# A change to a kernel

A Trainium2 kernel in Tile for eight cores. Each change is traced through the code before it is run; then its result is given, and at the end why.

## The inputs

From the reference program:

~~~python
kernel_name = 'mk_conv_attn_hybrid_d2_conv_nchw512_r2_1d8b85'
~~~

The reference program's inputs, by name, type and shape, before any split over the cores:

~~~text
x: bfloat16 [8, 256, 32, 32]
L0_conv_gn_w: bfloat16 [256]
L0_conv_gn_b: bfloat16 [256]
L0_conv_w_qkv: bfloat16 [768, 256]
L0_conv_b_qkv: bfloat16 [768]
L0_conv_w_proj: bfloat16 [256, 256]
L0_conv_b_proj: bfloat16 [256]
L1_attn_Wqk: bfloat16 [256, 512]
L1_attn_bqk: bfloat16 [512]
L1_attn_lepe_w: bfloat16 [256, 1, 3]
L1_attn_lepe_b: bfloat16 [256]
L1_ffn_fc1_w: bfloat16 [1024, 256]
L1_ffn_fc1_b: bfloat16 [1024]
L1_ffn_fc2_w: bfloat16 [128, 1024]
L1_ffn_fc2_b: bfloat16 [128]
~~~

## The kernel

This version passes the check below.

~~~python
import contextlib
import math
import numpy as np
import ml_dtypes
from concourse import bass, mybir
from concourse.libnrt import (
    TRN2_NUM_CORES_PER_NODE,
    PhysicalAddress,
    get_dma_mask_from_physical,
    logical_to_physical_core_id,
)
BF = mybir.dt.bfloat16
F32 = mybir.dt.float32
ACT = mybir.ActivationFunctionType
ALU = mybir.AluOpType
AX = mybir.AxisListType
def input_shard_spec():
    return {"x": (("core_a", "core_b", "hbm"), None, None, None)}
def _consts():
    p = np.arange(128)
    parts = {}
    parts["ident"] = np.eye(128)
    parts["gn"] = (p[:, None] // 8 == p[None, :] // 8) / 8.0
    c = np.eye(256) - 1.0 / 256
    parts["cen"] = np.concatenate([c[:128], c[128:]], axis=1)
    n, m = 128, 256
    pos = np.linspace(0.0, 1.0, m, dtype=np.float32) * np.float32(n - 1)
    i0 = np.clip(np.floor(pos).astype(np.int32), 0, n - 2)
    w = pos - i0
    g = np.zeros((m, n))
    ch = np.arange(m)
    for cp in range(m):
        g[cp, i0[cp]] += 0.5 * (1 - w[cp])
        g[cp, i0[cp] + 1] += 0.5 * w[cp]
    parts["g"] = np.concatenate([g[:128], g[128:]], axis=1)
    ll = 1.0 * (ch[:, None] // 2 == p[None, :])
    parts["ll"] = np.concatenate([ll[:128], ll[128:]], axis=1)
    parts["e"] = 0.5 * (ch[None, :] // 2 == p[:, None])
    parts["pair"] = -0.25 * (p[:, None] // 2 == p[None, :] // 2)
    parts["mask"] = 1.0 * (p[:, None] // 32 == p[None, :] // 32)
    parts["e4"] = 1.0 * ((p[:, None] == p[None, :] // 32))
    rot = np.zeros((128, 128))
    for d in range(128):
        if d % 32 < 16:
            rot[d, d + 16] = -1.0
        else:
            rot[d, d - 16] = 1.0
    parts["rot"] = rot
    parts["rott"] = rot.T
    inv = 1.0 / 10000.0 ** (np.arange(0, 32, 2) / 32.0)
    t = np.arange(1024)
    ang = t[:, None] * inv[None, :]
    parts["cosc"] = np.cos(ang).T[p % 16]
    parts["sinc"] = np.sin(ang).T[p % 16]
    parts["cost"] = np.cos(ang).reshape(8, 128, 16).transpose(1, 0, 2).reshape(128, 128)
    parts["sint"] = np.sin(ang).reshape(8, 128, 16).transpose(1, 0, 2).reshape(128, 128)
    parts = {k: parts[k] for k in ["ident", "gn", "mask", "e4"] + [k for k in parts if k not in ("ident", "gn", "mask", "e4")]}
    off = 0
    cols = {}
    for k, v in parts.items():
        cols[k] = (off, v.shape[1])
        off += v.shape[1]
    arr = np.concatenate([v.astype(np.float32) for v in parts.values()], axis=1)
    return np.ascontiguousarray(arr.astype(ml_dtypes.bfloat16)), cols
def kernel(tc, ins, outs):
    nc = tc.nc
    out = outs[0]
    arr, cols = _consts()
    cdram = nc.inline_tensor(arr, name="hyb_consts")
    scale = 1.0 / math.sqrt(32.0)
    with (
        tc.sbuf_pool(name="const", bufs=1) as cp,
        tc.sbuf_pool(name="big", bufs=1) as bp,
        tc.sbuf_pool(name="work", bufs=2) as wp,
    ):
        stages = contextlib.ExitStack()
        def banks(name):
            stages.close()
            pp = stages.enter_context(tc.psum_pool(name=name, bufs=1))
            return lambda nm, tag="b": pp.tile([128, 512], F32, name=nm, tag=tag, bufs=7 if tag == "b" else 1)
        ps = banks("ps0")
        res = bp.tile([128, 2, 2, 512], BF, name="res")
        obuf = bp.tile([128, 2, 8, 2, 512], BF, name="obuf")
        EN = mybir.EngineType
        xs = bp.tile([128, 2, 1024], BF, name="xs", tag="sh_xs")
        xin = ins["x"][0].rearrange("(m p) h w -> p m (h w)", p=128)
        cst = cp.tile([128, arr.shape[1]], BF, name="cst")
        wq = bp.tile([128, 6, 256], BF, name="wq")
        st = cp.tile([16, 128], BF, name="st")
        two = lambda k: ins[k].rearrange("(a b) -> a b", b=128)
        bqkv = ins["L0_conv_b_qkv"].rearrange("(g h w) -> g h w", g=2, w=96)
        st3 = st[:].rearrange("r (h w) -> r h w", w=32)
        early = cols["cen"][0]
        nc.sync.dma_start(out=xs[:, 0, :], in_=xin[:, 0, :])
        nc.scalar.dma_start(out=xs[:, 1, :], in_=xin[:, 1, :])
        nc.sync.dma_start(out=cst[:, :early], in_=cdram[:, :early])
        nc.scalar.dma_start(out=st[0:2, :], in_=two("L0_conv_gn_w"))
        nc.sync.dma_start(out=wq[:], in_=ins["L0_conv_w_qkv"].rearrange("(b p) c -> p b c", p=128))
        nc.scalar.dma_start(out=st[2:4, :], in_=two("L0_conv_gn_b"))
        nc.scalar.preload_act_table_set("natural_log_exp_and_others")
        for g in range(2):
            nc.gpsimd.dma_start(out=st3[4 + g:5 + g], in_=bqkv[g:g + 1, :, 0:32])
            nc.gpsimd.dma_start(out=st3[6 + g:7 + g], in_=bqkv[g:g + 1, :, 32:64])
        bv = cp.tile([128, 256], BF, name="bv")
        nc.vector.memset(bv[:], 0.0)
        nc.gpsimd.dma_start(
            out=bv[0:1, :].rearrange("p (h w) -> p h w", w=32),
            in_=ins["L0_conv_b_qkv"].rearrange("(o h w) -> o h w", o=1, w=96)[:, :, 64:96],
        )
        nc.sync.dma_start(out=st[8:10, :], in_=two("L0_conv_b_proj"))
        nc.sync.dma_start(out=st[10:12, :], in_=two("L1_attn_lepe_b"))
        nc.sync.dma_start(out=st[12:13, :], in_=two("L1_ffn_fc2_b"))
        ones = cp.tile([128, 512], BF, name="ones")
        nc.vector.memset(ones[:], 1.0)
        onem = cp.tile([128, 128], BF, name="onem")
        nc.vector.memset(onem[:], 1.0 / 256)
        onek = cp.tile([128, 128], BF, name="onek")
        nc.vector.memset(onek[:], 1.0 / 1024)
        epsc = cp.tile([128, 3], F32, name="epsc")
        nc.vector.memset(epsc[:, 0:2], 1e-5)
        nc.vector.memset(epsc[:, 2:3], 1e-6)
        bk = cp.tile([128, 512], BF, name="bk")
        nc.vector.memset(bk[:], 0.0)
        def C(name, a=0, b=None):
            o, n = cols[name]
            return cst[:, o + a:o + (n if b is None else b)]
        ident = C("ident")
        mm = nc.tensor.matmul
        def evac(eng, out, in_):
            (nc.scalar.copy if eng is nc.scalar else eng.tensor_copy)(out=out, in_=in_)
        order = contextlib.ExitStack()
        order.enter_context(tc.manual_schedule(engines={EN.PE, EN.Activation, EN.DVE}))
        def warm_up(n):
            for _ in range(n):
                mm(warm, lhsT=ones[:, 0:128], rhs=ones[:], start=True, stop=True)
        warm = ps("warm", "w")[:]
        warm_up(9)
        gnf = cp.tile([128, 128], F32, name="gnf")
        nc.scalar.copy(out=gnf[:], in_=C("gn"))
        wT = bp.tile([128, 2, 3, 256], BF, name="wT")
        for k in range(2):
            for g in range(2):
                wtp = ps("wtp")
                for b in range(3):
                    mm(wtp[:, b * 128:(b + 1) * 128], lhsT=wq[:, 3 * g + b, k * 128:(k + 1) * 128], rhs=ident, start=True, stop=True)
                nc.scalar.copy(out=wT[:, k, :, g * 128:(g + 1) * 128].rearrange("p j (h w) -> p j h w", w=32), in_=wtp[:, 0:384].rearrange("p (h j w) -> p j h w", j=3, w=32))
        s6 = wp.tile([128, 2, 2, 6], F32, name="s6", bufs=1)
        mv = wp.tile([128, 2, 2], F32, name="mv", bufs=1)
        for m in range(2):
            for h in range(2):
                nc.vector.bn_stats(out=s6[:, m, h, :], in_=xs[:, m, h * 512:(h + 1) * 512])
            nc.vector.bn_aggr(out=mv[:, m, :], in_=s6[:, m, :, :].rearrange("p a b -> p (a b)"))
            nc.vector.scalar_tensor_tensor(out=mv[:, m, 1:2], in0=mv[:, m, 0:1], scalar=mv[:, m, 0:1], in1=mv[:, m, 1:2], op0=ALU.mult, op1=ALU.add)
        gp, cps = ps("gp"), ps("cps")
        mm(gp[:, 0:4], lhsT=gnf[:], rhs=mv[:].rearrange("p a b -> p (a b)"), start=True, stop=True)
        mm(cps[:, 0:13], lhsT=st[0:13, :], rhs=ident[0:13, 0:13], start=True, stop=True)
        gs = wp.tile([128, 2, 2], F32, name="gs", bufs=1)
        gv = wp.tile([128, 2], F32, name="gv", bufs=1)
        col = cp.tile([128, 24], F32, name="col")
        gA = wp.tile([128, 2], F32, name="gA", bufs=1)
        gB = wp.tile([128, 2], F32, name="gB", bufs=1)
        nc.vector.tensor_copy(out=gs[:].rearrange("p a b -> p (a b)"), in_=gp[:, 0:4])
        nc.vector.tensor_mul(out=gv[:], in0=gs[:, :, 0], in1=gs[:, :, 0])
        nc.vector.tensor_sub(out=gv[:], in0=gs[:, :, 1], in1=gv[:])
        nc.scalar.activation(out=gv[:], in_=gv[:], func=ACT.Ln, bias=epsc[:, 0:1])
        nc.scalar.activation(out=gv[:], in_=gv[:], func=ACT.Exp, scale=-0.5)
        nc.vector.tensor_copy(out=col[:, 0:13], in_=cps[:, 0:13])
        nc.vector.tensor_mul(out=gA[:], in0=gv[:], in1=col[:, 0:2])
        nc.vector.tensor_mul(out=gB[:], in0=gs[:, :, 0], in1=gA[:])
        nc.vector.tensor_sub(out=gB[:], in0=col[:, 2:4], in1=gB[:])
        xn = bp.tile([128, 2, 1024], BF, name="xn", tag="sh_xn")
        for m in range(2):
            nc.vector.tensor_scalar(out=xn[:, m, :], in0=xs[:, m, :], scalar1=gA[:, m:m + 1], scalar2=gB[:, m:m + 1], op0=ALU.mult, op1=ALU.add)
        warm_up(10)
        wpj = bp.tile([128, 2, 256], BF, name="wpj")
        wqk = bp.tile([128, 2, 512], BF, name="wqk")
        f1 = bp.tile([128, 8, 256], BF, name="f1", tag="sh_f1")
        f2 = bp.tile([128, 1024], BF, name="f2")
        lw = cp.tile([2, 384], BF, name="lw")
        st2 = cp.tile([8, 128], BF, name="st2")
        nc.sync.dma_start(out=cst[:, early:], in_=cdram[:, early:])
        nc.sync.dma_start(out=wpj[:], in_=ins["L0_conv_w_proj"].rearrange("(b p) c -> p b c", p=128))
        nc.sync.dma_start(out=f1[:], in_=ins["L1_ffn_fc1_w"].rearrange("(b p) c -> p b c", p=128))
        nc.sync.dma_start(out=f2[:], in_=ins["L1_ffn_fc2_w"][:, :])
        nc.sync.dma_start(out=lw[:], in_=ins["L1_attn_lepe_w"].rearrange("(a b) o k -> a (b o k)", a=2))
        nc.sync.dma_start(out=st2[:], in_=two("L1_ffn_fc1_b"))
        nc.sync.dma_start(out=bk[0:1, :], in_=ins["L1_attn_bqk"].rearrange("(o c) -> o c", o=1))
        nc.sync.dma_start(out=wqk[:], in_=ins["L1_attn_Wqk"].rearrange("(b p) c -> p b c", p=128))
        xb = bp.tile([128, 2, 1024], BF, name="xb")
        xbl = bp.tile([128, 2, 1024], BF, name="xbl")
        qk = bp.tile([128, 2, 2, 1024], BF, name="qk", tag="sh_qk")
        kz = [bp.tile([128, 4, 1024], BF, name="kz", tag="sh_kz%d" % g) for g in range(2)]
        for g in range(2):
            nc.gpsimd.memset(kz[g][:], 0.0)
        vt = bp.tile([128, 8, 256], BF, name="vt", tag="sh_vt")
        fac = cp.tile([128, 2], F32, name="fac")
        flag = cp.tile([4, 2], BF, name="flag")
        H = [slice(0, 512), slice(512, 1024)]
        def proj(p, j, g, h):
            for k in range(2):
                mm(p, lhsT=wT[:, k, j, g * 128:(g + 1) * 128], rhs=xn[:, k, H[h]], start=(k == 0), stop=(k == 1))
        def proj_evac(eng, p, j, g, sl):
            bias = col[:, 4 + 2 * j + g:5 + 2 * j + g]
            if eng is nc.scalar:
                nc.scalar.activation(out=qk[:, j, g, sl], in_=p, func=ACT.Identity, bias=bias)
            else:
                nc.vector.tensor_scalar(out=qk[:, j, g, sl], in0=p, scalar1=bias, scalar2=scale if j == 0 else 1.0, op0=ALU.add, op1=ALU.mult)
        def proj_v(tt, p=None):
            p = psa("pv", tt % 2) if p is None else p
            for t in range(2):
                sl = p[:, t * 256:(t + 1) * 256]
                tok = (tt * 2 + t) * 128
                for k in range(2):
                    mm(sl, lhsT=xn[:, k, tok:tok + 128], rhs=wT[:, k, 2, :], start=(k == 0), stop=False)
                mm(sl, lhsT=ones[:, 0:128], rhs=bv[:], start=False, stop=True)
            return p
        def proj_v_evac(tt, p):
            nc.scalar.copy(out=vt[:, tt * 2:tt * 2 + 2, :], in_=p[:].rearrange("p (t c) -> p t c", c=256))
        class Bound:
            def __init__(self, g):
                self.g = g
            def squares(self):
                self.x2 = []
                for j in range(2):
                    x2 = wp.tile([128, 1024], BF, name="x2", tag="sq")
                    if self.g == 0:
                        nc.scalar.activation(out=x2[:], in_=qk[:, j, self.g, :], func=ACT.Square)
                    else:
                        nc.vector.tensor_mul(out=x2[:], in0=qk[:, j, self.g, :], in1=qk[:, j, self.g, :])
                    self.x2.append(x2)
            def norms(self):
                self.p = p = psa("nn", 0) if self.g == 0 else ps("nn")
                for j in range(2):
                    for b in range(8):
                        mm(p[:, (j * 8 + b) * 4:(j * 8 + b) * 4 + 4], lhsT=self.x2[j][:, b * 128:(b + 1) * 128], rhs=C("mask")[:, 0:128:32], start=True, stop=True)
            def max1(self):
                self.n8 = wp.tile([128, 2, 4], BF, name="n8")
                nc.vector.tensor_reduce(out=self.n8[:], in_=self.p[:, 0:64].rearrange("p (j b h) -> p j h b", j=2, b=8), axis=AX.X, op=ALU.max)
            def turn(self):
                for j in range(2):
                    mm(self.p[0:4, 64 + j * 128:64 + (j + 1) * 128], lhsT=self.n8[:, j, :], rhs=ident, start=True, stop=True)
            def max2(self):
                g = self.g
                n2 = wp.tile([4, 4], F32, name="n2")
                self.f4 = wp.tile([4, 1], BF, name="f4")
                nc.vector.tensor_reduce(out=n2[:, 0:2], in_=self.p[0:4, 64:320].rearrange("p (j t) -> p j t", j=2), axis=AX.X, op=ALU.max)
                nc.vector.tensor_scalar(out=n2[:, 2:3], in0=n2[:, 0:1], scalar1=n2[:, 1:2], scalar2=4096.0 / 6084.0, op0=ALU.mult, op1=ALU.mult)
                nc.vector.tensor_scalar(out=n2[:, 3:4], in0=n2[:, 2:3], scalar1=4096.0, scalar2=1.0, op0=ALU.max, op1=ALU.mult)
                nc.vector.reciprocal(out=n2[:, 3:4], in_=n2[:, 3:4])
                nc.vector.tensor_scalar(out=self.f4[:], in0=n2[:, 3:4], scalar1=4096.0, scalar2=1.0, op0=ALU.mult, op1=ALU.mult)
                nc.vector.tensor_scalar(out=flag[:, g:g + 1], in0=n2[:, 2:3], scalar1=4096.0, scalar2=1.0, op0=ALU.is_gt, op1=ALU.mult)
            def spread(self):
                mm(self.p[:, 400:401], lhsT=C("e4")[0:4, :], rhs=self.f4[:], start=True, stop=True)
            def apply(self):
                g = self.g
                nc.vector.tensor_copy(out=fac[:, g:g + 1], in_=self.p[:, 400:401])
                for sl in (slice(0, 256), slice(256, 1024)) if g == 0 else (slice(0, 1024),):
                    for hh in range(4):
                        r = slice(32 * hh, 32 * hh + 32)
                        nc.vector.tensor_scalar(out=kz[g][r, hh, sl], in0=qk[r, 1, g, sl], scalar1=fac[r, g:g + 1], scalar2=1.0, op0=ALU.mult, op1=ALU.mult)
        a_sb = bp.tile([128, 2, 1024], BF, name="a_sb")
        def scores(ksrc, g, js, hh):
            s = ps("sc")
            r = slice(32 * hh, 32 * hh + 32)
            for h in range(2):
                mm(s[:, H[h]], lhsT=ksrc[r, js], rhs=qk[r, 0, g, H[h]], start=True, stop=True)
            return s
        def scores_z(g, js, hh):
            s = ps("sc")
            for h in range(2):
                mm(s[:, H[h]], lhsT=kz[g][:, hh, js], rhs=qk[:, 0, g, H[h]], start=True, stop=True)
            return s
        def blk():
            e4 = wp.tile([128, 4, 1024], BF, name="e4", bufs=3)
            z4 = wp.tile([128, 4], F32, name="z4", bufs=4)
            rz = wp.tile([128, 4], F32, name="rz", bufs=4)
            return e4, z4, rz
        def expo(b, hh, s, bias=None, accum=False):
            kw = {}
            if bias is not None:
                kw["bias"] = bias
            if accum:
                kw["accum_out"] = b[1][:, hh:hh + 1]
            nc.scalar.activation(out=b[0][:, hh, :], in_=s[:], func=ACT.Exp, **kw)
        def row_max(nm, hh, s):
            nc.vector.tensor_reduce(out=nm[:, hh:hh + 1], in_=s[:], axis=AX.X, op=ALU.max, negate=True)
        def tree(b):
            h1 = wp.tile([128, 4, 512], BF, name="h1", tag="w4", bufs=3)
            nc.vector.tensor_add(out=h1[:], in0=b[0][:, :, 0:512], in1=b[0][:, :, 512:1024])
            nc.vector.tensor_add(out=h1[:, :, 0:256], in0=h1[:, :, 0:256], in1=h1[:, :, 256:512])
            nc.vector.tensor_add(out=h1[:, :, 0:128], in0=h1[:, :, 0:128], in1=h1[:, :, 128:256])
            nc.vector.tensor_reduce(out=b[1][:], in_=h1[:, :, 0:128], axis=AX.X, op=ALU.add)
        def norm_v(b, g, js):
            nc.vector.reciprocal(out=b[2][:], in_=b[1][:])
            vn = wp.tile([128, 4, 32], BF, name="vn", bufs=4)
            nc.vector.tensor_tensor(out=vn[:], in0=vt[:, js, g * 128:(g + 1) * 128].rearrange("p o (h w) -> p (o h) w", w=32), in1=b[2][:].unsqueeze(2).to_broadcast([128, 4, 32]), op=ALU.mult)
            return vn
        def weigh(pa, b, vn, first, last):
            for h in range(2):
                for hh in range(4):
                    mm(pa[h][32 * hh:32 * hh + 32, :], lhsT=vn[:, hh, :], rhs=b[0][:, hh, H[h]], start=first, stop=last, tile_position=(0, 32 * hh), skip_group_check=True)
        wpT = bp.tile([128, 2, 512], BF, name="wpT")
        f1t = bp.tile([128, 2, 1024], BF, name="f1t", tag="sh_f1t")
        f1e = bp.tile([128, 1024], BF, name="f1e")
        w2t = bp.tile([128, 8, 128], BF, name="w2t")
        dg = cp.tile([128, 3, 2, 128], BF, name="dg")
        gb = cp.tile([128, 8], F32, name="gb")
        xbc = bp.tile([128, 2, 1024], BF, name="xbc")
        flagi = cp.tile([1, 1], mybir.dt.int32, name="flagi")
        def prep_x():
            for m in range(2):
                nc.gpsimd.tensor_scalar(out=xb[:, m, :], in0=xs[:, m, :], scalar1=col[:, 8 + m:9 + m], scalar2=1.0, op0=ALU.add, op1=ALU.mult)
            for m in range(2):
                nc.gpsimd.tensor_scalar(out=xbl[:, m, :], in0=xb[:, m, :], scalar1=col[:, 10 + m:11 + m], scalar2=1.0, op0=ALU.add, op1=ALU.mult)
        def prep_small():
            p = ps("smp")
            lw3 = lw[:].rearrange("a (b k) -> a b k", k=3)
            for j in range(3):
                mm(p[:, 2 * j:2 + 2 * j], lhsT=lw3[:, :, j], rhs=ident[0:2, 0:2], start=True, stop=True)
            mm(p[:, 8:16], lhsT=st2[:], rhs=ident[0:8, 0:8], start=True, stop=True)
            mm(p[0:1, 600:602], lhsT=ones[0:4, 0:1], rhs=flag[:], start=True, stop=True)
            yield
            nc.vector.tensor_copy(out=col[:, 13:19], in_=p[:, 0:6])
            nc.vector.tensor_copy(out=gb[:], in_=p[:, 8:16])
            fl = wp.tile([1, 1], F32, name="fl", bufs=1)
            nc.vector.tensor_reduce(out=fl[:], in_=p[0:1, 600:602], axis=AX.X, op=ALU.add)
            nc.vector.tensor_copy(out=flagi[:], in_=fl[:])
            for j in range(3):
                for m in range(2):
                    nc.gpsimd.tensor_scalar(out=dg[:, j, m, :], in0=ident, scalar1=col[:, 13 + 2 * j + m:14 + 2 * j + m], scalar2=1.0, op0=ALU.mult, op1=ALU.mult)
        def prep_wp(k):
            p = ps("wpp")
            for kk in range(2):
                mm(p[:, 512:768], lhsT=wpj[:, kk, k * 128:(k + 1) * 128], rhs=C("cen", kk * 256, kk * 256 + 256), start=(kk == 0), stop=(kk == 1))
            for kk in range(2):
                mm(p[:, kk * 128:(kk + 1) * 128], lhsT=wpj[:, kk, k * 128:(k + 1) * 128], rhs=ident, start=True, stop=True)
            yield
            nc.vector.tensor_copy(out=wpT[:, k, :].rearrange("p (a b) -> p a b", a=2), in_=p[:].rearrange("p (a b) -> p a b", a=2)[:, :, 0:256])
        def prep_f1t(k):
            p = ps("f1p")
            for b in range(8):
                mm(p[:, b * 128:(b + 1) * 128], lhsT=f1[:, b, k * 128:(k + 1) * 128], rhs=ident, start=True, stop=True)
            yield
            nc.vector.tensor_copy(out=f1t[:, k, :], in_=p[:])
        def prep_f1e():
            p = ps("f1ep")
            for h in range(2):
                for k in range(2):
                    mm(p[:, H[h]], lhsT=C("g", k * 128, k * 128 + 128), rhs=f1t[:, k, H[h]], start=(k == 0), stop=(k == 1))
            yield
            nc.vector.tensor_copy(out=f1e[:], in_=p[:])
        def prep_w2t():
            p = ps("w2p")
            for b in range(8):
                mm(p[:, b * 128:(b + 1) * 128], lhsT=f2[:, b * 128:(b + 1) * 128], rhs=ident, start=True, stop=True)
            yield
            nc.vector.tensor_copy(out=w2t[:].rearrange("p b c -> p (b c)"), in_=p[:])
        def prep_xbc(m):
            p = ps("xbcp")
            for h in range(2):
                for k in range(2):
                    mm(p[:, h * 512:(h + 1) * 512], lhsT=C("cen", k * 256 + m * 128, k * 256 + m * 128 + 128), rhs=xb[:, k, h * 512:(h + 1) * 512], start=(k == 0), stop=(k == 1))
            yield
            nc.vector.tensor_copy(out=xbc[:, m, :], in_=p[:])
        y1 = bp.tile([128, 2, 1026], BF, name="y1")
        nc.gpsimd.memset(y1[:, :, 0:1], 0.0)
        nc.gpsimd.memset(y1[:, :, 1025:1026], 0.0)
        for h in range(2):
            for j in range(2):
                p = ps("pqk")
                proj(p[:], j, 0, h)
                proj_evac((nc.vector, nc.scalar)[j], p[:], j, 0, H[h])
        stages.close()
        pp = stages.enter_context(tc.psum_pool(name="ps1", bufs=1))
        ps = lambda nm: pp.tile([128, 1024], F32, name=nm, tag="s", bufs=3)
        psa = lambda nm, h: pp.tile([128, 512], F32, name=nm, tag="a%d" % h, bufs=1)
        k0 = qk[:, 1, 0, :]
        B0, B1 = Bound(0), Bound(1)
        b = blk()
        nm = wp.tile([128, 4], F32, name="nm", bufs=2)
        js = slice(0, 128)
        s = [scores(k0, 0, js, hh) for hh in range(3)]
        B0.squares()
        row_max(nm, 0, s[0])
        expo(b, 0, s[0], nm[:, 0:1], True)
        B0.norms()
        row_max(nm, 1, s[1])
        expo(b, 1, s[1], nm[:, 1:2], True)
        B0.max1()
        B0.turn()
        s.append(scores(k0, 0, js, 3))
        row_max(nm, 2, s[2])
        expo(b, 2, s[2], nm[:, 2:3], True)
        B0.max2()
        pv = proj_v(1)
        B0.spread()
        row_max(nm, 3, s[3])
        expo(b, 3, s[3], nm[:, 3:4], True)
        B0.apply()
        proj_v_evac(1, pv)
        prep_x()
        def proj1(j):
            p = ps("pqk1")
            for h in range(2):
                proj(p[:, H[h]], j, 1, h)
            yield
            proj_evac(nc.vector, p[:], j, 1, slice(0, 1024))
            if j == 1:
                B1.squares()
        def v0():
            p = proj_v(0)
            yield
            proj_v_evac(0, p)
        def v23():
            p = ps("pv2")
            proj_v(2, p[:, 0:512])
            proj_v(3, p[:, 512:1024])
            yield
            nc.vector.tensor_copy(out=vt[:, 4:8, :], in_=p[:].rearrange("p (t c) -> p t c", c=256))
        def bound1():
            B1.norms()
            yield
            B1.max1()
            B1.turn()
            B1.max2()
            B1.spread()
            B1.apply()
        side = {
            1: [v23()], 2: [proj1(0)], 3: [proj1(1)], 4: [bound1()], 5: [prep_small()], 6: [prep_wp(0)],
            7: [prep_wp(1)], 8: [prep_f1t(0), prep_f1t(1)], 9: [prep_xbc(0)], 10: [prep_xbc(1)],
            11: [prep_f1e()], 12: [prep_w2t()],
        }
        acc_steps = (0, 3, 6, 9, 15)
        blks = {0: b}
        vns = {}
        pas = {}
        waiting = []
        def av(i):
            g, j = divmod(i, 8)
            if j == 0:
                pas[g] = [psa("pa", h) for h in range(2)]
            weigh(pas[g], blks.pop(i), vns.pop(i), j == 0, j == 7)
        def vnorm(i):
            if i not in acc_steps:
                tree(blks[i])
            vns[i] = norm_v(blks[i], i // 8, slice(i % 8, i % 8 + 1))
        for i in range(1, 16):
            g, j = divmod(i, 8)
            b = blks[i] = blk()
            js = slice(j * 128, (j + 1) * 128)
            s = [scores_z(g, js, hh) for hh in range(2)]
            if i == 1:
                pv = v0()
                next(pv)
                next(pv, None)
            for fn in waiting:
                next(fn, None)
            waiting = side.get(i, [])
            vnorm(i - 1)
            for hh in range(2):
                expo(b, hh, s[hh], accum=i in acc_steps)
            if i >= 2:
                av(i - 2)
                if i == 9:
                    for h in range(2):
                        nc.vector.tensor_copy(out=a_sb[:, 0, H[h]], in_=pas[0][h][:])
            for hh in (2, 3):
                s1 = scores_z(g, js, hh)
                expo(b, hh, s1, accum=i in acc_steps)
            for fn in waiting:
                next(fn)
        warm = ps("warm")[:, 0:512]
        warm_up(5)
        av(14)
        warm_up(4)
        vnorm(15)
        av(15)
        for h in range(2):
            evac((nc.vector, nc.scalar)[h], a_sb[:, 1, H[h]], pas[1][h][:])
        order.close()
        bad = nc.values_load(flagi[0:1, 0:1], min_val=0, max_val=256)
        with tc.If(bad > 0):
            for g in range(2):
                acc = wp.tile([128, 1024], F32, name="acc", tag="w4", bufs=3)
                nc.vector.memset(acc[:], 0.0)
                with tc.For_i(0, 8) as j:
                    b = blk()
                    nm = wp.tile([128, 4], F32, name="nm", bufs=2)
                    kb = wp.tile([128, 128], BF, name="kb", bufs=2)
                    nc.vector.tensor_copy(out=kb[:], in_=qk[:, 1, g, bass.ds(j * 128, 128)])
                    for hh in range(4):
                        s1 = scores(kb, g, slice(0, 128), hh)
                        row_max(nm, hh, s1)
                        expo(b, hh, s1, nm[:, hh:hh + 1], True)
                    pa = [psa("pax", h) for h in range(2)]
                    weigh(pa, b, norm_v(b, g, bass.ds(j, 1)), True, True)
                    for h in range(2):
                        nc.vector.tensor_add(out=acc[:, H[h]], in0=acc[:, H[h]], in1=pa[h][:])
                nc.vector.tensor_copy(out=a_sb[:, g, :], in_=acc[:])
        ps = banks("ps2")
        order = contextlib.ExitStack()
        order.enter_context(tc.manual_schedule(engines={EN.PE, EN.Activation, EN.DVE, EN.Pool}))
        qcs = bp.tile([128, 2, 2, 1024], BF, name="qcs", tag="sh_qk")
        qc, qs_ = qcs[:, 0], qcs[:, 1]
        kv_ = bp.tile([128, 2, 8, 256], BF, name="kv_", tag="sh_kz0")
        kt, vv = kv_[:, 0], kv_[:, 1]
        qu = bp.tile([128, 2, 2, 1024], BF, name="qu", tag="sh_kz1")
        qn, uu = qu[:, 0], qu[:, 1]
        kc = bp.tile([128, 8, 256], BF, name="kc", tag="sh_f1")
        ks = bp.tile([128, 8, 256], BF, name="ks", tag="sh_f1t")
        t2 = bp.tile([128, 2, 1024], BF, name="t2", tag="sh_xn")
        w2 = bp.tile([128, 2, 1024], BF, name="w2", tag="sh_xs")
        sp = bp.tile([128, 2, 512], BF, name="sp")
        M12 = wp.tile([128, 2, 2, 128], BF, name="M12", bufs=1)
        bd = wp.tile([128, 2, 128], BF, name="bd", bufs=1)
        ab = wp.tile([128, 2, 2, 128], BF, name="ab", bufs=1)
        mask = C("mask")
        maskk = wp.tile([128, 128], BF, name="maskk", bufs=1)
        nc.gpsimd.tensor_scalar(out=maskk[:], in0=mask, scalar1=1.0 / 1024, scalar2=1.0, op0=ALU.mult, op1=ALU.mult)
        N = range(2)
        warm = ps("warm", "w")[:]
        f32h = lambda nm: wp.tile([128, 512], F32, name=nm, tag="f32h", bufs=6)
        bfh = lambda nm: wp.tile([128, 512], BF, name=nm, tag="bfh", bufs=6)
        def square(pc):
            sq = bfh("sq")
            nc.scalar.activation(out=sq[:], in_=pc[:], func=ACT.Square)
            return sq
        def variance(sq):
            pv = ps("pvar")
            for m in N:
                mm(pv[:], lhsT=onem[:], rhs=sq[m][:], start=(m == 0), stop=(m == 1))
            return pv
        def rstd(pv):
            rs = f32h("rs")
            nc.scalar.activation(out=rs[:], in_=pv[:], func=ACT.Ln, bias=epsc[:, 0:1])
            nc.scalar.activation(out=rs[:], in_=rs[:], func=ACT.Exp, scale=-0.5)
            return rs
        def scaled(dst, pc, rs):
            nc.vector.tensor_tensor(out=dst, in0=pc[:], in1=rs[:], op=ALU.mult)
        def elu_exp(src):
            u, e = f32h("u"), bfh("eu")
            nc.scalar.activation(out=u[:], in_=src[:], func=ACT.Relu, scale=-1.0)
            nc.scalar.activation(out=e[:], in_=u[:], func=ACT.Exp, scale=-1.0)
            return e
        def elu1(dst, src, e):
            nc.vector.scalar_tensor_tensor(out=dst, in0=src[:], scalar=1.0, in1=e[:], op0=ALU.add, op1=ALU.max)
        def centred(n, m):
            pc = ps("pc")
            mm(pc[:], lhsT=ident, rhs=xbc[:, m, H[n]], start=True, stop=False)
            for k in N:
                mm(pc[:], lhsT=wpT[:, k, 256 + m * 128:256 + m * 128 + 128], rhs=a_sb[:, k, H[n]], start=False, stop=(k == 1))
            return pc
        def keys(b):
            pk = ps("pk")
            for t in N:
                tok = 1 + b * 256 + t * 128
                o = pk[:, t * 256:(t + 1) * 256]
                for k in N:
                    mm(o, lhsT=y1[:, k, tok:tok + 128], rhs=wqk[:, k, 256:512], start=(k == 0), stop=False)
                mm(o, lhsT=ones[:, 0:128], rhs=bk[:, 256:512], start=False, stop=True)
            return pk
        def values(b):
            pv = ps("pvv")
            for t in N:
                tok = 1 + b * 256 + t * 128
                for k in N:
                    mm(pv[:, t * 256 + k * 128:t * 256 + (k + 1) * 128], lhsT=y1[:, k, tok:tok + 128], rhs=ident, start=True, stop=True)
            return pv
        def flat(t, b):
            return t[:, 2 * b:2 * b + 2, :].rearrange("p t c -> p (t c)")
        def queries(n, m):
            pq = ps("pq")
            for k in N:
                mm(pq[:], lhsT=wqk[:, k, m * 128:(m + 1) * 128], rhs=y1[:, k, 1 + n * 512:513 + n * 512], start=(k == 0), stop=False)
            mm(pq[:], lhsT=bk[:, m * 128:(m + 1) * 128], rhs=ones[:], start=False, stop=True)
            return pq
        def rope_k(eng, dst, b, table):
            t2_ = slice(b * 2, b * 2 + 2)
            tab = C(table, b * 32, b * 32 + 32).rearrange("p (t w) -> p t w", w=16).unsqueeze(2).to_broadcast([128, 2, 16, 16])
            eng.tensor_mul(out=dst[:, t2_, :].rearrange("p t (h w) -> p t h w", w=16), in0=kt[:, t2_, :].rearrange("p t (h w) -> p t h w", w=16), in1=tab)
        def rope_q(eng, dst, n, m, table):
            eng.tensor_mul(out=dst[:, m, H[n]], in0=qn[:, m, H[n]], in1=C(table, n * 512, n * 512 + 512))
        def resid(n, m):
            pu = ps("pu")
            for k in N:
                mm(pu[:], lhsT=wpT[:, k, m * 128:m * 128 + 128], rhs=a_sb[:, k, H[n]], start=(k == 0), stop=False)
            for j in range(3):
                mm(pu[:], lhsT=dg[:, j, m, :], rhs=y1[:, m, n * 512 + j:n * 512 + j + 512], start=False, stop=(j == 2))
            return pu
        def resid_evac(n, m, pu):
            nc.vector.tensor_tensor(out=uu[:, m, H[n]], in0=pu[:], in1=xbl[:, m, H[n]], op=ALU.add)
        def y1s(n):
            return [y1[:, m, 1 + n * 512:513 + n * 512] for m in N]
        pc = [[None] * 2, [None] * 2]
        sq = [[None] * 2, [None] * 2]
        for m in N:
            pc[0][m] = centred(0, m)
            sq[0][m] = square(pc[0][m])
        pc[1][0] = centred(1, 0)
        sq[1][0] = square(pc[1][0])
        pv0 = variance(sq[0])
        rs0 = rstd(pv0)
        pc[1][1] = centred(1, 1)
        sq[1][1] = square(pc[1][1])
        warm_up(2)
        pv1 = variance(sq[1])
        for m in N:
            scaled(y1s(0)[m], pc[0][m], rs0)
        rs1 = rstd(pv1)
        for m in N:
            scaled(y1s(1)[m], pc[1][m], rs1)
        lls = [bfh("lls") for _ in N]
        hg = wp.tile([128, 2, 8, 256], BF, name="hg", tag="e4", bufs=3)
        def denom(n, m):
            pd = ps("pd")
            mm(pd[:], lhsT=bd[:, m, :], rhs=qn[:, m, H[n]], start=True, stop=True)
            zl, zb = f32h("zl"), bfh("zb")
            nc.scalar.activation(out=zl[:], in_=pd[:], func=ACT.Ln, bias=epsc[:, 2:3])
            nc.scalar.activation(out=zb[:], in_=zl[:], func=ACT.Exp, scale=-1.0)
            return zb
        def linear(n, m):
            pt = ps("pt")
            mm(pt[:], lhsT=M12[:, m, 0, :], rhs=qc[:, m, H[n]], start=True, stop=False)
            mm(pt[:], lhsT=M12[:, m, 1, :], rhs=qs_[:, m, H[n]], start=False, stop=True)
            return pt
        def add_linear(n, m, pt, zb):
            t2n = t2[:, m, H[n]]
            nc.vector.tensor_tensor(out=t2n, in0=pt[:], in1=zb[:], op=ALU.mult)
            nc.vector.tensor_add(out=t2n, in0=t2n, in1=uu[:, m, H[n]])
        def centred2(n, m):
            pc = ps("pc2")
            for k in N:
                mm(pc[:], lhsT=C("cen", k * 256 + m * 128, k * 256 + m * 128 + 128), rhs=t2[:, k, H[n]], start=(k == 0), stop=(k == 1))
            return pc
        def ln2_out(n, pcs, rs):
            y2 = [bfh("y2") for _ in N]
            for m in N:
                scaled(y2[m][:], pcs[m], rs)
                y2p = y2[m][:].rearrange("p (i two) -> p i two", two=2)
                nc.vector.tensor_add(out=sp[:, m, n * 256:(n + 1) * 256], in0=y2p[:, :, 0], in1=y2p[:, :, 1])
            return y2
        def low(n):
            p = ps("pll")
            for k in N:
                mm(p[:, 0:256], lhsT=C("ll", k * 128, k * 128 + 128), rhs=sp[:, k, n * 256:(n + 1) * 256], start=(k == 0), stop=(k == 1))
            nc.vector.tensor_copy(out=lls[n][:, 0:256], in_=p[:, 0:256])
        def plus(n, y2):
            for m in N:
                nc.vector.tensor_add(out=w2[:, m, H[n]], in0=t2[:, m, H[n]], in1=y2[m][:])
        pq = [[None] * 2, [None] * 2]
        eq = [[None] * 2, [None] * 2]
        pvv = [None] * 4
        def copy_v(b):
            nc.scalar.copy(out=flat(vv, b), in_=pvv[b][:])
        def query(n, m):
            pq[n][m] = queries(n, m)
            eq[n][m] = elu_exp(pq[n][m])
        def query_out(n, m):
            elu1(qn[:, m, H[n]], pq[n][m], eq[n][m])
        for b in range(4):
            pk = keys(b)
            ek = elu_exp(pk)
            pvv[b] = values(b)
            if b:
                copy_v(b - 1)
            elu1(flat(kt, b), pk, ek)
            rope_k(nc.vector, kc, b, "cost")
            rope_k(nc.gpsimd if b < 2 else nc.vector, ks, b, "sint")
        query(0, 0)
        copy_v(3)
        query(0, 1)
        pkm = ps("pkm")
        for m in N:
            ms = slice(m * 128, (m + 1) * 128)
            for t in range(8):
                mm(pkm[:, ms], lhsT=kt[:, t, ms], rhs=onek[:], start=(t == 0), stop=(t == 7))
        nc.vector.tensor_mul(out=bd[:], in0=pkm[:, 0:256].rearrange("p (m c) -> p m c", m=2), in1=mask.unsqueeze(1).to_broadcast([128, 2, 128]))
        pkv = ps("pkv")
        for m in N:
            ms = slice(m * 128, (m + 1) * 128)
            for i, l in enumerate((kc, ks)):
                for t in range(8):
                    mm(pkv[:, m * 256 + i * 128:m * 256 + (i + 1) * 128], lhsT=l[:, t, ms], rhs=vv[:, t, ms], start=(t == 0), stop=(t == 7))
        query_out(0, 0)
        rope_q(nc.gpsimd, qs_, 0, 0, "sinc")
        zb0 = [denom(0, 0), None]
        query_out(0, 1)
        zb0[1] = denom(0, 1)
        nc.vector.tensor_mul(out=ab[:].rearrange("p m i c -> p (m i) c"), in0=pkv[:].rearrange("p (a c) -> p a c", c=128), in1=maskk[:].unsqueeze(1).to_broadcast([128, 4, 128]))
        rope_q(nc.vector, qc, 0, 0, "cosc")
        rope_q(nc.vector, qc, 0, 1, "cosc")
        rope_q(nc.vector, qs_, 0, 1, "sinc")
        pm = ps("pm")
        for m in N:
            o = pm[:, m * 256:m * 256 + 128]
            mm(o, lhsT=ident, rhs=ab[:, m, 0, :], start=True, stop=False)
            mm(o, lhsT=C("rott"), rhs=ab[:, m, 1, :], start=False, stop=True)
            o = pm[:, m * 256 + 128:m * 256 + 256]
            mm(o, lhsT=C("rot"), rhs=ab[:, m, 0, :], start=True, stop=False)
            mm(o, lhsT=ident, rhs=ab[:, m, 1, :], start=False, stop=True)
        query(1, 0)
        nc.vector.tensor_copy(out=M12[:].rearrange("p m a b -> p (m a b)"), in_=pm[:])
        pu0 = [resid(0, m) for m in N]
        query(1, 1)
        for m in N:
            resid_evac(0, m, pu0[m])
        pt0 = [linear(0, m) for m in N]
        for m in N:
            add_linear(0, m, pt0[m], zb0[m])
        query_out(1, 0)
        query_out(1, 1)
        pc2 = [[centred2(0, m) for m in N], None]
        sq0 = [square(pc2[0][m]) for m in N]
        zb1 = [denom(1, 0), None]
        pv0 = variance(sq0)
        rs0 = rstd(pv0)
        zb1[1] = denom(1, 1)
        for m in N:
            rope_q(nc.vector, qc, 1, m, "cosc")
            rope_q(nc.vector, qs_, 1, m, "sinc")
        pu1 = [resid(1, m) for m in N]
        pt1 = [linear(1, m) for m in N]
        for m in N:
            resid_evac(1, m, pu1[m])
        y20 = ln2_out(0, pc2[0], rs0)
        for m in N:
            add_linear(1, m, pt1[m], zb1[m])
        low(0)
        pc2[1] = [centred2(1, m) for m in N]
        sq1 = [square(pc2[1][m]) for m in N]
        pv1 = variance(sq1)
        rs1 = rstd(pv1)
        nc.scalar.preload_act_table_set("gelu_and_others")
        plus(0, y20)
        y21 = ln2_out(1, pc2[1], rs1)
        pos = [None, None]
        def fc1(n, bb):
            p = ps("ph")
            mm(p[:, 0:256], lhsT=f1e[:, bb * 128:(bb + 1) * 128], rhs=lls[n][:, 0:256], start=True, stop=True)
            nc.scalar.activation(out=hg[:, n, bb, :], in_=p[:, 0:256], func=ACT.Gelu, bias=gb[:, bb:bb + 1])
        def fc2(n, bb):
            if bb == 0:
                pos[n] = ps("po")
            mm(pos[n][:, 0:256], lhsT=w2t[:, bb, :], rhs=hg[:, n, bb, :], start=(bb == 0), stop=(bb == 7))
        def finish(n):
            lo = bfh("lo")
            nc.vector.tensor_scalar(out=lo[:, 0:256], in0=pos[n][:, 0:256], scalar1=col[:, 12:13], scalar2=1.0, op0=ALU.add, op1=ALU.mult)
            for m in N:
                p = ps("pex")
                mm(p[:, 0:256], lhsT=C("pair"), rhs=sp[:, m, n * 256:(n + 1) * 256], start=True, stop=False)
                mm(p[:, 0:256], lhsT=C("e", m * 128, m * 128 + 128), rhs=lo[:, 0:256], start=False, stop=True)
                nc.vector.tensor_tensor(
                    out=res[:, n, m, :].rearrange("p (i two) -> p i two", two=2),
                    in0=p[:, 0:256].unsqueeze(2).to_broadcast([128, 256, 2]),
                    in1=w2[:, m, H[n]].rearrange("p (i two) -> p i two", two=2),
                    op=ALU.add,
                )
        for bb in range(4):
            fc1(0, bb)
        low(1)
        for bb in range(4, 8):
            fc1(0, bb)
            fc2(0, bb - 4)
        plus(1, y21)
        for bb in range(4):
            fc1(1, bb)
            fc2(0, bb + 4)
        finish(0)
        for bb in range(4, 8):
            fc1(1, bb)
            fc2(1, bb - 4)
        for bb in range(4, 8):
            fc2(1, bb)
        finish(1)
        order.close()
        stages.close()
        ov = out.rearrange("r (m p) h w -> p r m (h w)", p=128)
        with tc.collective(replica_groups=[list(range(8))], shared_outs=[obuf[:]], sems=14) as cc:
            for arm in tc.SwitchCoreId([mybir.EngineType.Pool, mybir.EngineType.SP], n=TRN2_NUM_CORES_PER_NODE):
                me = arm.logical % 8
                node = arm.node_id_4
                root = logical_to_physical_core_id(arm.logical - me, node)
                pa = PhysicalAddress.from_phys(root, node_id=node)
                mask_ = get_dma_mask_from_physical(arm.pa.phys, root)
                if not me:
                    cc.wait_entry_barrier(synchronizes=[obuf[:]])
                for n in range(2):
                    if me:
                        cc.remote_dma(
                            obuf[:, n, me].rearrange("p m c -> p (m c)"),
                            res[:, n].rearrange("p m c -> p (m c)"),
                            remote_sem=cc.sems[n * 7 + me - 1], pid=pa.pnc, routing_id=pa.rid, dma_engine_mask=mask_,
                        )
                    else:
                        nc.sync.dma_start(out=ov[:, 0, :, H[n]], in_=res[:, n])
                        for r in range(1, 8):
                            sender = logical_to_physical_core_id(arm.logical + r, node)
                            inc = bin(get_dma_mask_from_physical(sender, root)).count("1")
                            cc.wait_inc(cc.sems[n * 7 + r - 1], inc, acquire=[obuf[:, n, r]])
                            nc.sync.dma_start(out=ov[:, r, :, H[n]], in_=obuf[:, n, r])
~~~

## The check

Each version is built for the chip and then run in the instruction-level simulator with its race detector on. The run must end, and the outputs must be finite and agree with the reference within bounds. A version can fail by a data race, a semaphore race, a deadlock, NaN or inf, wrong values, a read of memory that it has not written, or a refusal by the build. The simulator fills memory that was never written with NaN and refuses most reads of bytes that still belong to an earlier tile. Tile gives a tile its slot at its first write; tiles of one tag take their slots in the order in which the code first writes them, while other ready work may be reordered; a deadlock over slots is found when the kernel is built. The race detector takes semaphore waits and drains, with what follows from them, as order. Queue order serves between TensorE's matmuls and transposes, except in the row-tile case below; on another engine it does not order a compute instruction's write after an earlier compute instruction's read, whatever the distance. It also counts as data races, when nothing orders them, two engines on one PSUM bank and 32-partition quadrant, reads included; two matmuls from different row tiles of one tiling mode into one bank and quadrant; and two Pool instructions in which different Q7 cores both read or both write the same 16 partitions, the cores being counted from each operand's start partition. A wait on an engine's compute instruction covers its earlier compute instructions. Most reads of SBUF or PSUM bytes last written under another tensor's name are refused, padding included.

## Change 1, to the kernel above

~~~diff
--- before.py
+++ after.py
@@ -426,9 +426,8 @@
             B1.spread()
             B1.apply()
         side = {
-            1: [v23()], 2: [proj1(0)], 3: [proj1(1)], 4: [bound1()], 5: [prep_small()], 6: [prep_wp(0)],
-            7: [prep_wp(1)], 8: [prep_f1t(0), prep_f1t(1)], 9: [prep_xbc(0)], 10: [prep_xbc(1)],
-            11: [prep_f1e()], 12: [prep_w2t()],
+            1: [v23()], 2: [proj1(0)], 3: [proj1(1)], 4: [bound1()], 5: [prep_small()], 6: [prep_wp(0)], 7: [prep_wp(1)],
+            8: [prep_f1t(0)], 9: [prep_f1t(1)], 10: [prep_xbc(0)], 11: [prep_xbc(1)], 12: [prep_f1e()], 13: [prep_w2t()],
         }
         acc_steps = (0, 3, 6, 9, 15)
         blks = {0: b}
@@ -449,16 +448,16 @@
             b = blks[i] = blk()
             js = slice(j * 128, (j + 1) * 128)
             s = [scores_z(g, js, hh) for hh in range(2)]
-            if i == 1:
-                pv = v0()
-                next(pv)
-                next(pv, None)
             for fn in waiting:
                 next(fn, None)
             waiting = side.get(i, [])
             vnorm(i - 1)
             for hh in range(2):
                 expo(b, hh, s[hh], accum=i in acc_steps)
+            if i == 1:
+                pv = v0()
+                next(pv)
+                next(pv, None)
             if i >= 2:
                 av(i - 2)
                 if i == 9:
@@ -657,35 +656,41 @@
             eq[n][m] = elu_exp(pq[n][m])
         def query_out(n, m):
             elu1(qn[:, m, H[n]], pq[n][m], eq[n][m])
+        pu0 = [None, None]
         for b in range(4):
             pk = keys(b)
             ek = elu_exp(pk)
             pvv[b] = values(b)
             if b:
                 copy_v(b - 1)
+            if b >= 2:
+                pu0[b - 2] = resid(0, b - 2)
             elu1(flat(kt, b), pk, ek)
             rope_k(nc.vector, kc, b, "cost")
             rope_k(nc.gpsimd if b < 2 else nc.vector, ks, b, "sint")
+            if b == 2:
+                resid_evac(0, 0, pu0[0])
         query(0, 0)
         copy_v(3)
         query(0, 1)
+        query(1, 0)
         pkm = ps("pkm")
         for m in N:
             ms = slice(m * 128, (m + 1) * 128)
             for t in range(8):
                 mm(pkm[:, ms], lhsT=kt[:, t, ms], rhs=onek[:], start=(t == 0), stop=(t == 7))
+        resid_evac(0, 1, pu0[1])
         nc.vector.tensor_mul(out=bd[:], in0=pkm[:, 0:256].rearrange("p (m c) -> p m c", m=2), in1=mask.unsqueeze(1).to_broadcast([128, 2, 128]))
+        query_out(0, 0)
+        rope_q(nc.gpsimd, qs_, 0, 0, "sinc")
         pkv = ps("pkv")
         for m in N:
             ms = slice(m * 128, (m + 1) * 128)
             for i, l in enumerate((kc, ks)):
                 for t in range(8):
                     mm(pkv[:, m * 256 + i * 128:m * 256 + (i + 1) * 128], lhsT=l[:, t, ms], rhs=vv[:, t, ms], start=(t == 0), stop=(t == 7))
-        query_out(0, 0)
-        rope_q(nc.gpsimd, qs_, 0, 0, "sinc")
-        zb0 = [denom(0, 0), None]
         query_out(0, 1)
-        zb0[1] = denom(0, 1)
+        zb0 = [denom(0, m) for m in N]
         nc.vector.tensor_mul(out=ab[:].rearrange("p m i c -> p (m i) c"), in0=pkv[:].rearrange("p (a c) -> p a c", c=128), in1=maskk[:].unsqueeze(1).to_broadcast([128, 4, 128]))
         rope_q(nc.vector, qc, 0, 0, "cosc")
         rope_q(nc.vector, qc, 0, 1, "cosc")
@@ -698,41 +703,34 @@
             o = pm[:, m * 256 + 128:m * 256 + 256]
             mm(o, lhsT=C("rot"), rhs=ab[:, m, 0, :], start=True, stop=False)
             mm(o, lhsT=ident, rhs=ab[:, m, 1, :], start=False, stop=True)
-        query(1, 0)
         nc.vector.tensor_copy(out=M12[:].rearrange("p m a b -> p (m a b)"), in_=pm[:])
-        pu0 = [resid(0, m) for m in N]
         query(1, 1)
-        for m in N:
-            resid_evac(0, m, pu0[m])
         pt0 = [linear(0, m) for m in N]
         for m in N:
             add_linear(0, m, pt0[m], zb0[m])
+        pu1 = [resid(1, 0), None]
         query_out(1, 0)
-        query_out(1, 1)
+        rope_q(nc.gpsimd, qs_, 1, 0, "sinc")
         pc2 = [[centred2(0, m) for m in N], None]
         sq0 = [square(pc2[0][m]) for m in N]
+        query_out(1, 1)
+        rope_q(nc.gpsimd, qs_, 1, 1, "sinc")
         zb1 = [denom(1, 0), None]
         pv0 = variance(sq0)
         rs0 = rstd(pv0)
         zb1[1] = denom(1, 1)
+        pu1[1] = resid(1, 1)
         for m in N:
             rope_q(nc.vector, qc, 1, m, "cosc")
-            rope_q(nc.vector, qs_, 1, m, "sinc")
-        pu1 = [resid(1, m) for m in N]
+        for m in N:
+            resid_evac(1, m, pu1[m])
         pt1 = [linear(1, m) for m in N]
-        for m in N:
-            resid_evac(1, m, pu1[m])
+        warm_up(4)
         y20 = ln2_out(0, pc2[0], rs0)
+        nc.scalar.preload_act_table_set("gelu_and_others")
+        low(0)
         for m in N:
             add_linear(1, m, pt1[m], zb1[m])
-        low(0)
-        pc2[1] = [centred2(1, m) for m in N]
-        sq1 = [square(pc2[1][m]) for m in N]
-        pv1 = variance(sq1)
-        rs1 = rstd(pv1)
-        nc.scalar.preload_act_table_set("gelu_and_others")
-        plus(0, y20)
-        y21 = ln2_out(1, pc2[1], rs1)
         pos = [None, None]
         def fc1(n, bb):
             p = ps("ph")
@@ -757,18 +755,29 @@
                 )
         for bb in range(4):
             fc1(0, bb)
-        low(1)
+        plus(0, y20)
+        pc2[1] = []
         for bb in range(4, 8):
             fc1(0, bb)
             fc2(0, bb - 4)
+            if bb in (5, 6):
+                pc2[1].append(centred2(1, bb - 5))
+        sq1 = [square(pc2[1][m]) for m in N]
+        for bb in range(4, 8):
+            fc2(0, bb)
+        nc.scalar.preload_act_table_set("natural_log_exp_and_others")
+        pv1 = variance(sq1)
+        rs1 = rstd(pv1)
+        nc.scalar.preload_act_table_set("gelu_and_others")
+        finish(0)
+        warm_up(10)
+        y21 = ln2_out(1, pc2[1], rs1)
+        low(1)
         plus(1, y21)
-        for bb in range(4):
+        for bb in range(8):
             fc1(1, bb)
-            fc2(0, bb + 4)
-        finish(0)
-        for bb in range(4, 8):
-            fc1(1, bb)
-            fc2(1, bb - 4)
+            if bb >= 4:
+                fc2(1, bb - 4)
         for bb in range(4, 8):
             fc2(1, bb)
         finish(1)
~~~

### Trace

1. The diff, in order.
 - `side`: the two `prep_f1t` generators split over steps 8 and 9, the later entries move one step, `prep_w2t` lands on 13. PSUM tag "s" (3 slots of 2 banks).
 - `v0()` at `i == 1`: moves from before `vnorm(i - 1)` to after the two `expo` calls. Touches tag "a0" and `vt[:, 0:2, :]`.
 - Key loop: `resid(0, m)` moves into b = 2 and 3. `query(1, 0)`, `resid_evac(0, 1)` and the `denom` calls move. Tags "b" (7), "bfh" (6), "f32h" (6).
 - Second half: `resid(1, m)`, ropes of `qs_` on `nc.gpsimd`, `warm_up(4)`, an earlier Gelu table load, `low(0)` before `add_linear(1, m)`.
 - Tail: `centred2(1, m)` inside the fc loop, a table switch back and forth, `finish(0)` before `ln2_out(1)`, a regrouped fc1/fc2 loop.

2. `side`. Is any product read before its generator finishes? A generator starts at the end of step i and its second half runs at step i+1, through `next(fn, None)`. `prep_f1t(0)` evacuates at 9, `prep_f1t(1)` at 10. `prep_f1e` starts at 12 and reads both halves of `f1t`. `prep_xbc` starts at 10 and 11 and reads `xb` from `prep_x()`. `prep_w2t` starts at 13 and evacuates at 14, within `range(1, 16)`. Each step now holds one side tile of tag "s" instead of two at step 8. Closed.

3. `v0`. Who writes `vt[:, 0, :]`? The tile is `vt = bp.tile([128, 8, 256], BF, name="vt", tag="sh_vt")`, with no memset. Its writers in the attention phase are:
 - `proj_v_evac(1, pv)` before the loop: `vt[:, tt * 2:tt * 2 + 2, :]` with tt = 1, so blocks 2 and 3;
 - `v0()`: `proj_v_evac(0, p)`, blocks 0 and 1;
 - `v23()`: `vt[:, 4:8, :]`, blocks 4 to 7.
 Blocks 0 and 1 therefore come from `v0` alone.

4. First trip by hand, i = 1, g = 0, j = 1. `scores_z` for hh = 0, 1. `waiting` is empty. `waiting = side.get(1)`, which is `[v23()]`, not yet started. Then `vnorm(0)`: 0 is in `acc_steps`, so no `tree`, and `vns[0] = norm_v(blks[0], 0, slice(0, 1))`. Inside, `in0=vt[:, js, g * 128:(g + 1) * 128]` is `vt[:, 0:1, 0:128]`. Only after that, and after two `expo` calls, does `pv = v0()` run, whose second `next` issues the copy into `vt[:, 0:2, :]`.

5. Can scheduling put the write ahead of the read? The read is traced before the write, so the dependency recorded is a write after a read: the ACT copy in `proj_v_evac(0, p)` is made to wait for the DVE multiply, not the reverse. PE, Activation and DVE are also under `tc.manual_schedule`, so issue order follows the code. Nothing on PE or ACT before the read touches blocks 0 and 1. The multiply therefore meets bytes that no instruction has written, on every schedule.

6. Could those bytes hold anything valid? "sh_vt" is used by this one tile, in pool `big`, open from the start with `bufs=1`. No earlier tile of the tag exists. The bytes are unwritten memory, which the simulator fills with NaN. If the read itself were let through, `vn` for block 0 would be NaN, `weigh(pas[0], ...)` with `first=True` would put it in the accumulators, and `a_sb[:, 0, ...]` would carry it on. The first event is the unwritten read.

7. Later trips: i = 2 calls `vnorm(1)`, which reads block 1, written at i = 1 by `v0`. i = 3 reads block 2, written before the loop. i = 5 reads block 4; `v23` evacuated at i = 2. Only block 0 is early. Its slot use is sound: "a0" takes `pv` before `av(0)` first writes `pa` at i = 2.

8. Do the "b" slots of the key loop cycle? `pq10` is now written before `pkm`, and is read by `query_out(1, 0)` after `add_linear(0, m)`. Between come pkm, pkv, two pd, pm, pq11, two pt. A strict rotation of 7 would make the first pt wait for `pq10`. The passing code, though, holds `po` while ph for (0,5) to (0,7) and (1,0) to (1,3) are written, seven later tiles, before `fc2(0, 7)`; a strict rotation would have locked there, so slots come from a free pool. Live at pt0: pq10, pq11, pt, pt, 4 of 7. The largest count near `pkm` is pu01, pq00, pq01, pq10, pkm, 5 of 7. Closed.

9. "bfh": at `query(1, 1)` eq10, zb00, zb01, eq11 are 4 of 6. At `low(0)` zb10, zb11, two y2, lls0 are 5 of 6. `sq1` adds two to lls0 once `plus(0, y20)` has released the y2 tiles. Closed.

10. Moved reads in the second phase. `resid(0, m)` reads `y1` columns up to 513, written by `scaled(y1s(1)[m], ...)` before the loop, and `a_sb`, `wpT`, `dg` from earlier. `resid_evac` writes `uu` before `add_linear` reads it. `rope_q(nc.gpsimd, qs_, 1, m, "sinc")` follows `query_out(1, m)`, and all its operands are SBUF, so the rule on the Trainium skill's page "PSUM — Partial Sum Buffer" that GpSimd cannot reach PSUM is kept. `low(0)` reads `sp` after `ln2_out(0)`.

11. Tail. `rstd` for `rs1` needs Ln and Exp; the natural-log set is preloaded just before it and Gelu after, while `Square` in `sq1` falls under the Gelu set. The Trainium skill's page "ScalarE: Activation LUTs" says a pass of the compiler back end puts a load before every activation needing one. `centred2(1, m)` reads `t2`, complete after `add_linear(1, m)`. `finish(0)` follows all eight `fc2(0, bb)`. At `fc2(1, 0)` `hg` is already written. No fault here.

12. Weighing: the one fault is the read of `vt[:, 0:1, 0:128]` by `vnorm(0)` ahead of its only writer in `v0()`. It is certain on every schedule and is met in the first loop trip. The forecast is a refused read of unwritten memory; if only values were checked, the same bytes would show as NaN.

Verdict before the run: it reads memory that it has not written, or goes out of bounds (chance of passing: 2 in 100).

### Result

The version read memory that it had not written, or went out of bounds.

~~~text
concourse.bass_interp.WorkerFailure: Worker process crashed during simulation: 1 (exit code 1), 2 (exit code 1), 3 (exit code 1), 4 (exit code 1), 5 (exit code 1), 6 (exit code 1), 7 (exit code 1), 8 (exit code 1)
Worker 1 raised RuntimeError: Attempt to read data for sbuf tensor vt_237 (id: 39) accessed memory that's uninitialized
(The other workers' errors are in this exception's `raised`, and on stderr.)
~~~

## Trying a fix

Steps 3 to 5 of the trace found this fault. The message's `vt_237` is the tile `vt`; at i = 1, `vnorm(0)` reads its block 0 before `v0()`, moved behind the two `expo` calls, writes it. Moving `vnorm(i - 1)` behind `v0()` supplies the order and keeps the later `v0()`.

~~~diff
--- before.py
+++ after.py
@@ -452,5 +452,4 @@
                 next(fn, None)
             waiting = side.get(i, [])
-            vnorm(i - 1)
             for hh in range(2):
                 expo(b, hh, s[hh], accum=i in acc_steps)
@@ -459,4 +458,5 @@
                 next(pv)
                 next(pv, None)
+            vnorm(i - 1)
             if i >= 2:
                 av(i - 2)
~~~

`vnorm(0)` now follows the copy into blocks 0 and 1, so its multiply waits for that copy. `vns[i - 1]` is still ready before `av(i - 1)` in the next step. VectorE keeps its issue order, since only ScalarE and TensorE work is passed. At i = 3, `z4` of block 3 is written before that of block 2, which four slots allow. The main risk left is a second fault in the reordered tail. Chance of passing: 87 in 100.

The patched version passed the check.

The run confirms the cause and the `z4` slot order; the patched version was not run on a chip. The patch cures the fault: the multiply now depends on the copy that writes block 0. It keeps `v0()` where the change put it. What it gives up is that, at `i == 1`, `vnorm(0)` must wait for a ScalarE copy queued behind two `expo` calls. The move on later trips needs no mending elsewhere.

## Why change 1 failed

Tile takes its dependencies from the order in which the code writes the accesses. A read written ahead of its only writer makes the writer wait, so no semaphore can put the write first. In the original kernel `v0()` ran to its end before `vnorm(i - 1)`; that order was the protection.

The rule that unwritten memory may as a rule not be read comes from the check. By the code, a chip would be harmed too: leftover bytes would stand in for the values of block 0 and reach `a_sb[:, 0, :]`. Not run.

The trace in hindsight. Steps 3 to 5 decided it, and step 6 predicted the uninitialized read ahead of any NaN. Step 8's list of the tiles in between is one short: `pu1 = [resid(1, 0), None]` also comes before `query_out(1, 0)`; its count of 4 at pt0 stands. Step 9 counts lls0 beside `sq1`, though its last reader, `fc1(0, 7)`, comes earlier in the code; the true count is lower. The patched version differs from the failing one only in the place of `vnorm(i - 1)`, and its pass settles that the slot counts of steps 8 and 9 cause no deadlock in the build. It also settles, for the simulator, the moved reads of step 10 and the tail order of step 11; step 11's remark that `Square` falls under the Gelu set rests on the order of the preloads alone. The chip is not run.

To carry over. When a change moves a producer such as `v0()` inside a software-pipelined loop, run the first trip by hand and check that every reader, including one called with `i - 1`, still comes after it in the code; Tile orders accesses as written and cannot supply a write that comes later.
